# A change to a kernel

A Trainium2 kernel in raw Bass. Each change is traced through the code before it is run; then its result is given, and at the end why.

## The inputs

From the reference program:

~~~python
kernel_name = 'mk_adj_resnorm_d1_adj_r2_bd391c'
_drawn_inputs = setup_inputs
def setup_inputs(seed: int=0):
    np.random.seed(seed)
    _w = jnp.asarray
    def _rec_inputs():
        import jax
        import jax.numpy as jnp
        _gk = jax.random.key(seed)
        x = -0.0004039 + 1 * jax.random.normal(jax.random.fold_in(_gk, 1), (64, 128, 384), jnp.float32)
        _w = (1.0 + jnp.arange(128, dtype=jnp.float32)) ** (-0.5)
        _w = _w / _w.mean()
        _pij = jnp.clip(0.125 * _w[:, None] * _w[None, :], 0.0, 1.0)
        _a = jax.random.uniform(jax.random.fold_in(_gk, 2), (64, 128, 128)) < _pij
        _af = _a.astype(jnp.float32)
        adj = _af
        return (x, adj)
    x, adj = _rec_inputs()
    def _L0_gnn_setup():
        import jax, jax.numpy as jnp
        import numpy as np
        B, S, H, L = (32, 256, 384, 2)
        def _layer_norm(z, a, b, eps=0.001):
            mu = jnp.mean(z, axis=-1, keepdims=True)
            sigma = jnp.std(z, axis=-1, keepdims=True, ddof=1)
            return (z - mu) / (sigma + eps) * a + b
        key = jax.random.key(seed)
        ks = jax.random.split(key, 6)
        hidden_state = jax.random.normal(ks[0], (B, S, H), dtype=jnp.float32)
        adjacency_matrix = (jax.random.uniform(ks[1], (B, S, S)) < 0.2).astype(jnp.float32)
        W_left = 0.05 * jax.random.normal(ks[2], (L, H, H), dtype=jnp.float32)
        W_right = 0.05 * jax.random.normal(ks[3], (L, H, H), dtype=jnp.float32)
        W_lin = 0.05 * jax.random.normal(ks[4], (L, H, H), dtype=jnp.float32)
        b_lin = jnp.zeros((L, H), dtype=jnp.float32)
        ln_a = jnp.ones((L, H), dtype=jnp.float32)
        ln_b = jnp.zeros((L, H), dtype=jnp.float32)
        return {'hidden_state': hidden_state, 'adjacency_matrix': adjacency_matrix, 'W_left': W_left, 'W_right': W_right, 'W_lin': W_lin, 'b_lin': b_lin, 'ln_a': ln_a, 'ln_b': ln_b}
    _L0_gnn_all = _L0_gnn_setup()
    _L0_gnn_in = {k: v for k, v in _L0_gnn_all.items() if k in ('W_left', 'W_right', 'W_lin', 'b_lin', 'ln_a', 'ln_b')}
    del _L0_gnn_all
    return {'x': x, 'adj': adj, 'L0_gnn_W_left': _L0_gnn_in['W_left'], 'L0_gnn_W_right': _L0_gnn_in['W_right'], 'L0_gnn_W_lin': _L0_gnn_in['W_lin'], 'L0_gnn_b_lin': _L0_gnn_in['b_lin'], 'L0_gnn_ln_a': _L0_gnn_in['ln_a'], 'L0_gnn_ln_b': _L0_gnn_in['ln_b']}
def setup_inputs(seed=0):
    import zlib
    import numpy as np
    out = dict(_drawn_inputs(seed))
    spreads = {'L0_gnn_b_lin': (0.0, 0.1), 'L0_gnn_ln_a': (1.0, 0.2), 'L0_gnn_ln_b': (0.0, 0.1)}
    factors = {}
    for name, (base, spread) in spreads.items():
        noise = np.random.default_rng([zlib.crc32(name.encode()), seed]).standard_normal(out[name].shape)
        drawn = base * np.exp(spread * noise) if base else spread * noise
        out[name] = jnp.asarray(drawn.astype(out[name].dtype))
    for name, factor in factors.items():
        out[name] = (out[name] * factor).astype(out[name].dtype)
    return out
~~~

## The kernel

This version passes the check below. Parts that the changes do not touch are left out, as marked.

~~~python
from contextlib import ExitStack
from math import sqrt
import concourse.bass as bass
from concourse import mybir
ALU = mybir.AluOpType
ACT = mybir.ActivationFunctionType
F32 = mybir.dt.float32
F32R = mybir.dt.float32r
P = 128
def gnn_resnorm_kernel(nc, x, adj, w_left, w_right, w_lin, b_lin, ln_a, ln_b, out):
    B, S, H = x.shape
    L = w_left.shape[0]
    G = 4
    KC = H // P
    NO = 2 * KC
    PAIRS = B // G // 2
    HV = H + 2
    assert S == P and L == 2 and B % (2 * G) == 0
    SCALE = 1.0 / sqrt(H)
    BESSEL = sqrt(H / (H - 1))
    x_g = x.rearrange("(g q) s h -> g s q h", q=G)
    adj_g = adj.rearrange("(g q) s t -> g s q t", q=G)
    out_g = out.rearrange("(g q) s h -> g s q h", q=G)
    with ExitStack() as ctx:
        def sb(name, shape, dt=F32):
            return ctx.enter_context(nc.sbuf_tensor(name, shape, dt))
        def sem(name):
            return ctx.enter_context(nc.semaphore(name))
        w_hi = [[sb(f"w{d}{l}_hi", [P, KC, H], F32R) for d in "LR"] for l in range(L)]
        w_lo = [[sb(f"w{d}{l}_lo", [P, KC, H], F32R) for d in "LR"] for l in range(L)]
        wlin_hi = [sb(f"wlinT{l}_hi", [P, KC, H], F32R) for l in range(L)]
        wlin_lo = [sb(f"wlinT{l}_lo", [P, KC, H], F32R) for l in range(L)]
# ... lines 33 to 43 left out
        h_full = sb("h_full", [P, 2, G * P])
        adjT = [sb(f"adjT{s}", [P, G, P]) for s in range(2)]
        mask = [sb(f"mask{s}", [P, G, 2, P]) for s in range(2)]
        adj_in = [sb(f"adj_in{s}", [P, G, P]) for s in range(2)]
        x_in = [sb(f"x_in{s}", [P, G, H]) for s in range(2)]
        x_res = sb("x_res", [P, G, H])
        c_sb = [sb(f"c_sb{i}", [P, G, HV]) for i in range(2)]
        y_out = sb("y_out", [P, G, H])
        b_bc = sb("b_bc", [P, L, H])
        a1_bc = sb("a1_bc", [P, H])
        b1_bc = sb("b1_bc", [P, H])
# ... lines 55 to 57 left out
        side_of = sb("side_of", [P, 2, P])
        half = sb("half", [P, G])
        mhalf = sb("mhalf", [P, G])
# ... lines 61 to 69 left out
        fvar = sb("fvar", [P, G])
        rstd = sb("rstd", [P, G])
        def bank(name):
            return ctx.enter_context(nc.psum_tensor(name, [P, 512], F32))
        ps_v = [bank(f"ps_v{i}") for i in range(2)]
        ps_n = [bank(f"ps_n{i}") for i in range(2)]
        ps_u = [bank(f"ps_u{i}") for i in range(2)]
        ps_c = bank("ps_c")
        ps_t = bank("ps_t")
        d_x = [sem(f"d_x{s}") for s in range(2)]
        d_adj = [sem(f"d_adj{s}") for s in range(2)]
        d_xres = sem("d_xres")
        d_out = sem("d_out")
# ... lines 83 to 88 left out
        pe_w = sem("pe_w")
        act_whi = sem("act_whi")
        dve_wlo = sem("dve_wlo")
# ... lines 92 to 94 left out
        pe_n = sem("pe_n")
        pe_u = sem("pe_u")
        pe_c = sem("pe_c")
        act_h = sem("act_h")
        act_thi = sem("act_thi")
        act_at = sem("act_at")
        act_vhi = sem("act_vhi")
        act_nhi = sem("act_nhi")
        act_exp = sem("act_exp")
        act_ehi = sem("act_ehi")
        act_c = sem("act_c")
        act_norm = sem("act_norm")
        dve_tlo = sem("dve_tlo")
        dve_vb = sem("dve_vb")
        dve_nlo = sem("dve_nlo")
        dve_um = sem("dve_um")
# ... lines 111 to 120 left out
        dve_fvar = sem("dve_fvar")
# ... lines 122 to 126 left out
        pool_rstd = sem("pool_rstd")
        pool_za = sem("pool_za")
        pool_z = sem("pool_z")
        pool_mask = sem("pool_mask")
        def need(eng, s, n):
            if not isinstance(n, int) or n > 0:
                eng.wait_ge(s, n)
        def run(eng, step):
            step(-1, 3, False, True, False, False)
            for u in range(4):
                step(0, u, True, True, u > 0, False)
            with eng.Fori(1, PAIRS - 1) as pair:
                for u in range(4):
                    step(pair, u, True, True, True, u < 2)
            for u in range(4):
                step(PAIRS - 1, u, True, u < 3, True, u < 2)
            step(PAIRS, 0, False, False, True, True)
            step(PAIRS, 1, False, False, False, True)
        block = ctx.enter_context(nc.Block())
        @block.sync
        def _(sp):
# ... lines 148 to 150 left out
            def load_w(i):
                sp.dma_start(stage[i], w_src[i].rearrange("(c p) h -> p c h", p=P)).then_inc(d_w[i], 16)
# ... lines 153 to 171 left out
            def step(pair, u, this, after, before, before2):
                slot = u % 2
                if this and after and u == 0:
                    need(sp, pe_t, 3 * (4 * pair + 1))
                    sp.dma_start(x_in[0][:, :, :], x_g[2 * pair + 2]).then_inc(d_x[0], 16)
                    need(sp, pool_mask, 2 * (2 * pair + 1))
                    sp.dma_start(adj_in[0][:, :, :], adj_g[2 * pair + 2]).then_inc(d_adj[0], 16)
                pair_at = pair if isinstance(pair, int) else sp.snap(2 * pair)
                if before2:
                    need(sp, dve_y, 4 * (2 * (pair - 1) + slot + 1))
                if before2 and u == 0:
                    sp.dma_start(x_res[:, :, :], x_g[2 * pair - 1]).then_inc(d_xres, 16)
                if this and u == 1:
                    if isinstance(pair, int) and pair == 0:
                        sp.wait_ge(dve_wlo, 9)
                    sp.dma_start(x_res[:, :, :], x_g[2 * pair if isinstance(pair, int) else pair_at])\
                        .then_inc(d_xres, 16)
                if this and after and u == 0 or this and after and u == 1:
                    if u == 1:
                        need(sp, pe_t, 3 * (4 * pair + 2))
                        sp.dma_start(x_in[1][:, :, :], x_g[2 * pair + 3]).then_inc(d_x[1], 16)
                        need(sp, pool_mask, 2 * (2 * pair + 2))
                        sp.dma_start(adj_in[1][:, :, :], adj_g[2 * pair + 3]).then_inc(d_adj[1], 16)
                if before2:
                    need(sp, dve_out, 4 * (2 * (pair - 1) + slot + 1))
                    sp.dma_start(out_g[2 * (pair - 1) + slot], y_out[:, :, :]).then_inc(d_out, 16)
            def last_pair(pair, u, this, after, before, before2):
                if isinstance(pair, int) and pair == PAIRS - 1:
                    if u == 0:
                        step(pair, 0, False, False, before, before2)
                    elif u == 1:
                        sp.wait_ge(dve_y, 4 * (2 * (pair - 1) + 2))
                        sp.dma_start(x_res[:, :, :], x_g[2 * pair]).then_inc(d_xres, 16)
                        sp.wait_ge(dve_out, 4 * (2 * (pair - 1) + 2))
                        sp.dma_start(out_g[2 * (pair - 1) + 1], y_out[:, :, :]).then_inc(d_out, 16)
                else:
                    step(pair, u, this, after, before, before2)
# ... lines 209 to 211 left out
        def _(pe):
            def product3(dst, parts, first, last):
                s_hi, s_lo, m_hi, m_lo = parts
                nc.tensor.matmul(dst, s_hi, m_hi, start=first, stop=False)
                nc.tensor.matmul(dst, s_hi, m_lo, start=False, stop=False)
                return nc.tensor.matmul(dst, s_lo, m_hi, start=False, stop=last)
            def wlin_transposes(l, stage):
                pe.wait_ge(d_w[3 * l], 16)
                for c in range(KC):
                    if l > 0 or c > 0:
                        pe.wait_ge(dve_wlo, 5 * l + c)
                    for o in range(KC):
                        last = nc.tensor.transpose(ps_c[:, o * P:(o + 1) * P],
                                                   stage[:, o, c * P:(c + 1) * P], ident[:, :])
                    last.then_inc(pe_w, 1)
            def step(pair, u, this, after, before, before2):
                k = 4 * pair + u
# ... lines 229 to 231 left out
                def values(q):
                    if q == 0:
                        need(pe, dve_tlo, 3 * (k + 1))
                    need(pe, dve_vb, 4 * k + q - 1)
                    for c in range(KC):
                        last = product3(ps_v[q % 2][:, 0:H],
                                        (hT_hi[hb][:, c, q, :], hT_lo[hb][:, c, q, :],
                                         wlin_hi[layer][:, c, :], wlin_lo[layer][:, c, :]),
                                        c == 0, c == KC - 1)
                    last.then_inc(pe_v, 1)
                def projection(o):
                    ch, side = divmod(o, 2)
                    need(pe, dve_nlo, 6 * k + o - 1)
                    for c in range(KC):
                        last = product3(ps_n[o % 2][:, :],
                                        (w_hi[layer][side][:, c, ch * P:(ch + 1) * P],
                                         w_lo[layer][side][:, c, ch * P:(ch + 1) * P],
                                         hT_hi[hb][:, c, :, :], hT_lo[hb][:, c, :, :]),
                                        c == 0, c == KC - 1)
                    last.then_inc(pe_n, 1)
                def scores(q):
                    if q == 0:
                        need(pe, dve_nlo, 6 * (k + 1))
                    if q % 2 == 0:
                        need(pe, dve_um, 2 * (k - 1) + q // 2 + 1)
                    for c in range(KC):
                        last = product3(ps_u[q // 2][:, (q % 2) * 256:(q % 2) * 256 + 256],
                                        (hT_hi[hb][:, c, q, :], hT_lo[hb][:, c, q, :],
                                         n_hi[:, c, q, :, :], n_lo[:, c, q, :, :]),
                                        c == 0, c == KC - 1)
                    if q % 2:
                        last.then_inc(pe_u, 1)
                def context(q):
                    need(pe, pool_elo, 2 * (k - 1) + q // 2 + 1)
                    need(pe, pool_vlo, 4 * (k - 1) + q + 1)
                    need(pe, act_vhi, 4 * (k - 1) + q + 1)
                    need(pe, act_c, 4 * (k - 1) + q)
                    product3(ps_c[:, 0:HV], (e_hi[:, q, :], e_lo[:, q, :], v_hi[pb][:, q, :],
                                             v_lo[pb][:, q, :]), True, True).then_inc(pe_c, 1)
                def transposes(c):
                    if u in (0, 3):
                        tp = pair + (u == 3)
                        src = x_in[pb]
                        if c == 0:
                            need(pe, d_x[pb], 16 * (tp + 1))
                    else:
                        src = c_sb[pb]
                        if c == 0:
                            need(pe, act_norm, 4 * k)
                    if c:
                        if u in (0, 3):
                            need(pe, dve_tlo, 3 * (k + 1) + c)
                        else:
                            need(pe, act_h, 3 * (2 * pair + u - 1) + c)
                    elif u == 0:
                        need(pe, act_at, 2 * pair + 1)
                    elif u == 1:
                        need(pe, act_at, 2 * pair + 2)
                    elif u == 2:
                        need(pe, act_h, 3 * (2 * pair + 1))
                    else:
                        need(pe, act_h, 3 * (2 * pair + 2))
                    for q in range(G):
                        last = nc.tensor.transpose(ps_t[:, q * P:(q + 1) * P],
                                                   src[:, q, c * P:(c + 1) * P], ident[:, :])
                    last.then_inc(pe_t, 1)
                def adj_transposes():
                    if u in (0, 3):
                        tp = pair + (u == 3)
                        need(pe, d_adj[pb], 16 * (tp + 1))
                        need(pe, dve_tlo, 3 * (k + 2))
                        for q in range(G):
                            last = nc.tensor.transpose(ps_t[:, q * P:(q + 1) * P],
                                                       adj_in[pb][:, q, :], ident[:, :])
                        last.then_inc(pe_at, 1)
                if first_unit:
                    pe.wait_ge(dve_wlo, 5)
                if this:
                    values(0)
                    values(1)
                    values(2)
                if before:
                    context(0)
                if this:
                    values(3)
                if before:
                    context(1)
                if this:
                    projection(0)
                if before:
                    context(2)
                if this:
                    projection(1)
                if before:
                    context(3)
                if this:
                    for o in range(2, NO):
                        projection(o)
                if first_unit:
                    wlin_transposes(1, x_res)
                for q in range(G):
                    if after and q < KC:
                        transposes(q)
                    if after and q == KC:
                        adj_transposes()
                    if this:
                        scores(q)
            pe.wait_ge(ident_ready, 1)
            wlin_transposes(0, c_sb[0])
            run(pe, step)
        @block.scalar
        def _(act):
            def split_hi(piece_out, piece_in):
                nc.scalar.activation(piece_out, piece_in, ACT.Copy).then_inc(act_whi, 1)
            def wlin_hi_parts(l):
                for c in range(KC):
                    act.wait_ge(pe_w, KC * l + c + 1)
                    split_hi(wlin_hi[l][:, c, :], ps_c[:, 0:H])
            def w_hi_parts(l, stage):
                for side in range(2):
                    act.wait_ge(d_w[3 * l + 1 + side], 16)
                    split_hi(w_hi[l][side][:, :, :], stage[side])
            def step(pair, u, this, after, before, before2):
# ... lines 355 to 357 left out
                def exponent(p):
                    need(act, dve_us, 2 * (k - 1) + p + 1)
                    nc.scalar.activation(ex[:, p], ex[:, p], ACT.Exp, scale=SCALE).then_inc(act_exp, 1)
                def e_high(p):
                    need(act, pool_e, 2 * (k - 1) + p + 1)
                    need(act, pe_c, 4 * (k - 2) + 2 * p + 2)
                    nc.scalar.activation(e_hi[:, 2 * p:2 * p + 2, :], ex[:, p], ACT.Copy)\
                        .then_inc(act_ehi, 1)
                def v_high(q):
                    need(act, dve_vb, 4 * k + q + 1)
                    need(act, pe_c, 4 * (k - 2) + q + 1)
                    nc.scalar.activation(v_hi[hb][:, q, 0:H], vb[:, q % 2, :], ACT.Copy)\
                        .then_inc(act_vhi, 1)
                def c_copy(q):
                    need(act, pe_c, 4 * (k - 1) + q + 1)
                    if u in (0, 3):
                        pass
                    nc.scalar.activation(c_sb[pb][:, q, :], ps_c[:, 0:HV], ACT.Copy).then_inc(act_c, 1)
                def n_high(o):
                    ch, side = divmod(o, 2)
                    need(act, pe_n, 6 * k + o + 1)
                    need(act, pe_u, 2 * k)
                    nc.scalar.activation(n_hi[:, ch, :, side, :],
                                         ps_n[o % 2][:, :].rearrange("p (q i) -> p q i", q=G),
                                         ACT.Copy).then_inc(act_nhi, 1)
                def normalize(q):
                    if q == 0:
                        need(act, dve_shift, k)
                    nc.scalar.activation(c_sb[pb][:, q, 0:H], c_sb[pb][:, q, 0:H], ACT.Identity,
                                         bias=shift[:, q:q + 1], scale=gain[:, q:q + 1])\
                        .then_inc(act_norm, 1)
                def h_high(c):
                    need(act, pe_t, 3 * (k + 1) + c + 1)
                    hi = hT_hi[pb][:, c, :, :]
                    if u in (0, 3):
                        nc.scalar.activation(hi, ps_t[:, :].rearrange("p (q i) -> p q i", q=G), ACT.Copy)\
                            .then_inc(act_thi, 1)
                        return
                    n = 3 * (2 * pair + u - 1) + c + 1
                    need(act, dve_tlo, 3 * (k + 1) + c - 1)
                    nc.scalar.activation(h_full[:, c % 2, :], ps_t[:, :], ACT.Relu,
                                         bias=b0_col[:, c:c + 1], scale=a0_col[:, c:c + 1])\
                        .then_inc(act_h, 1)
                    need(act, act_h, n)
                    nc.scalar.activation(hi, h_full[:, c % 2, :].rearrange("p (q i) -> p q i", q=G),
                                         ACT.Copy).then_inc(act_thi, 1)
                def adj_copy():
                    if u in (0, 3):
                        tp = pair + (u == 3)
                        need(act, pe_at, 2 * tp + pb + 1)
                        need(act, pool_e, 2 * k)
                        nc.scalar.activation(adjT[pb][:, :, :],
                                             ps_t[:, :].rearrange("p (q i) -> p q i", q=G), ACT.Copy)\
                            .then_inc(act_at, 1)
                if before:
                    exponent(0)
                if this:
                    v_high(0)
# ... lines 416 to 421 left out
                    e_high(1)
                if this:
                    v_high(2)
                if before:
                    c_copy(0)
                if this:
                    v_high(3)
                if before:
                    c_copy(1)
                if this:
                    n_high(0)
                if before:
                    c_copy(2)
                if this:
                    n_high(1)
                if before:
                    c_copy(3)
                if this:
                    n_high(2)
                    n_high(3)
                if before:
                    for q in range(G):
                        normalize(q)
# ... lines 445 to 452 left out
                        h_high(c)
                    adj_copy()
            act.wait_ge(d_small, 16 * 5)
            wlin_hi_parts(0)
            w_hi_parts(0, [c_sb[1][:, 0:KC, 0:H], y_out[:, 0:KC, :]])
            run(act, step)
        @block.vector
        def _(dve):
            def split_lo(n, piece_out, whole, piece_hi):
                dve.wait_ge(act_whi, n)
                nc.vector.tensor_tensor(piece_out, whole, piece_hi.bitcast(F32), ALU.subtract)\
                    .then_inc(dve_wlo, 1)
            def weight_lo_parts(l, stage):
                for c in range(KC):
                    split_lo(5 * l + c + 1, wlin_lo[l][:, c, :], ps_c[:, 0:H], wlin_hi[l][:, c, :])
                for side in range(2):
                    split_lo(5 * l + 4 + side, w_lo[l][side][:, :, :], stage[side],
                             w_hi[l][side][:, :, :])
            def step(pair, u, this, after, before, before2):
# ... lines 472 to 476 left out
                def masked(p):
                    need(dve, pe_u, 2 * (k - 1) + p + 1)
                    if p == 0 and u in (1, 2):
                        need(dve, pool_mask, 2 * (2 * pair + u))
                    nc.vector.tensor_tensor(um[:, p].rearrange("p q s i -> p (q s i)"), ps_u[p][:, :],
                                            mask[pb][:, 2 * p:2 * p + 2].rearrange("p q s i -> p (q s i)"),
                                            ALU.mult).then_inc(dve_um, 1)
                    need(dve, dve_um, 2 * (k - 1) + p + 1)
                    need(dve, pool_elo, 2 * (k - 2) + p + 1)
                    nc.vector.tensor_tensor(ex[:, p], um[:, p, :, 0, :], um[:, p, :, 1, :],
                                            ALU.add).then_inc(dve_us, 1)
                def v_bias(q):
                    need(dve, pe_v, 4 * k + q + 1)
                    need(dve, pool_vlo, 4 * k + q - 1)
                    need(dve, act_vhi, 4 * k + q - 1)
                    nc.vector.tensor_tensor(vb[:, q % 2, :], ps_v[q % 2][:, 0:H], b_bc[:, layer, :],
                                            ALU.add).then_inc(dve_vb, 1)
                def n_low(o):
                    ch, side = divmod(o, 2)
                    need(dve, act_nhi, 6 * k + o + 1)
                    nc.vector.tensor_tensor(n_lo[:, ch, :, side, :],
                                            ps_n[o % 2][:, :].rearrange("p (q i) -> p q i", q=G),
                                            n_hi[:, ch, :, side, :].bitcast(F32),
                                            ALU.subtract).then_inc(dve_nlo, 1)
                def stats(q):
                    need(dve, act_c, 4 * (k - 1) + q + 1)
                    nc.vector.bn_stats(bn[:, q, :], c_sb[pb][:, q, 0:H]).then_inc(dve_bn, 1)
                def aggregate():
                    need(dve, dve_bn, 4 * k)
                    need(dve, dve_den2, k - 1)
                    nc.vector.tensor_scalar(den[:, :], c_sb[pb][:, :, H], 1e-10, 1e-3, ALU.add, ALU.mult)\
                        .then_inc(dve_den, 1)
                    for q in range(G):
                        nc.vector.bn_aggr(mv[:, q, :], bn[:, q, :]).then_inc(dve_mv, 1)
                def layernorm_scalars():
                    need(dve, pool_std, k)
                    need(dve, dve_den, k)
                    nc.vector.scalar_tensor_tensor(den2[:, :], std[:, :], BESSEL, den[:, :],
                                                   ALU.mult, ALU.add).then_inc(dve_den2, 1)
                    need(dve, dve_den2, k)
                    need(dve, act_norm, 4 * (k - 1))
                    nc.vector.reciprocal(gain[:, :], den2[:, :]).then_inc(dve_gain, 1)
                    need(dve, dve_gain, k)
                    nc.vector.scalar_tensor_tensor(shift[:, :], mv[:, :, 0], -1.0, gain[:, :],
                                                   ALU.mult, ALU.mult).then_inc(dve_shift, 1)
                def residual(q):
                    if q == 0:
                        need(dve, d_xres, 16 * (j + 1))
                    need(dve, pool_z, 4 * j + q + 1)
                    nc.vector.scalar_tensor_tensor(c_sb[hb][:, q, 0:H], c_sb[hb][:, q, 0:H], 0.0,
                                                   x_res[:, q, :], ALU.max, ALU.add).then_inc(dve_y, 1)
                    need(dve, dve_y, 4 * j + q + 1)
                    nc.vector.bn_stats(fbn[:, q, :], c_sb[hb][:, q, 0:H]).then_inc(dve_fbn, 1)
                def final_scalars():
                    for q in range(G):
                        nc.vector.bn_aggr(fmv[:, q, :], fbn[:, q, :]).then_inc(dve_fmv, 1)
                    need(dve, dve_fmv, 4 * (j + 1))
                    nc.vector.tensor_scalar(fvar[:, :], fmv[:, :, 1], 1e-5, None, ALU.add)\
                        .then_inc(dve_fvar, 1)
                def final_apply(q):
                    if q == 0:
                        need(dve, pool_rstd, j + 1)
                        need(dve, d_out, 16 * j)
                    nc.vector.tensor_scalar(y_out[:, q, :], c_sb[hb][:, q, 0:H], fmv[:, q, 0:1],
                                            rstd[:, q:q + 1], ALU.subtract, ALU.mult)\
                        .then_inc(dve_out, 1)
                def h_low(c):
                    need(dve, act_thi, 3 * (k + 1) + c + 1)
                    src = ps_t[:, :] if u in (0, 3) else h_full[:, c % 2, :]
                    nc.vector.tensor_tensor(hT_lo[pb][:, c, :, :], src.rearrange("p (q i) -> p q i", q=G),
                                            hT_hi[pb][:, c, :, :].bitcast(F32),
                                            ALU.subtract).then_inc(dve_tlo, 1)
                if before:
                    masked(0)
                if this:
                    v_bias(0)
                if before:
                    masked(1)
                if this:
                    for q in range(1, G):
                        v_bias(q)
                if before:
                    stats(0)
                if this:
                    n_low(0)
                if before:
                    stats(1)
                    stats(2)
                if this:
                    n_low(1)
                if before:
                    stats(3)
                    aggregate()
                if this:
                    n_low(2)
                if before:
                    layernorm_scalars()
                if before2:
                    residual(0)
                if this:
                    n_low(3)
                if before2:
                    residual(1)
                    residual(2)
                if this:
                    n_low(4)
                if before2:
                    residual(3)
                    need(dve, dve_fbn, 4 * (j + 1))
                if this:
                    n_low(5)
                if before2:
                    final_scalars()
                    final_apply(0)
                    final_apply(1)
                if first_unit:
                    weight_lo_parts(1, [c_sb[1][:, 0:KC, 0:H], y_out[:, 0:KC, :]])
                for c in range(KC):
                    if after:
                        h_low(c)
                if before2:
                    final_apply(2)
                    final_apply(3)
            nc.vector.memset(half[:, :], 0.5)
            nc.vector.memset(mhalf[:, :], -0.5)
            for i in range(2):
                nc.vector.memset(v_hi[i][:, :, H:HV].bitcast(F32), 1.0)
                last = nc.vector.memset(v_lo[i][:, :, H:HV].bitcast(F32), 0.0)
            last.then_inc(dve_const, 1)
            dve.wait_ge(d_small, 16 * 5)
            weight_lo_parts(0, [c_sb[1][:, 0:KC, 0:H], y_out[:, 0:KC, :]])
            run(dve, step)
        @block.gpsimd
        def _(pool):
            def step(pair, u, this, after, before, before2):
                k = 4 * pair + u
                hb, pb = u % 2, (u + 1) % 2
                j = 2 * (pair - 1) + u % 2
                i = 2 * pair + (u - 3) if u == 3 else 2 * pair - 1
                def times_adj(p):
                    need(pool, act_exp, 2 * (k - 1) + p + 1)
                    nc.gpsimd.tensor_tensor(ex[:, p], ex[:, p], adjT[pb][:, 2 * p:2 * p + 2, :], ALU.mult)\
                        .then_inc(pool_e, 1)
                def e_low(p):
                    need(pool, act_ehi, 2 * (k - 1) + p + 1)
                    need(pool, pe_c, 4 * (k - 2) + 2 * p + 2)
                    nc.gpsimd.tensor_tensor(e_lo[:, 2 * p:2 * p + 2, :], ex[:, p],
                                            e_hi[:, 2 * p:2 * p + 2, :].bitcast(F32), ALU.subtract)\
                        .then_inc(pool_elo, 1)
                def v_low(q):
                    need(pool, act_vhi, 4 * k + q + 1)
                    nc.gpsimd.tensor_tensor(v_lo[hb][:, q, 0:H], vb[:, q % 2, :],
                                            v_hi[hb][:, q, 0:H].bitcast(F32), ALU.subtract)\
                        .then_inc(pool_vlo, 1)
                if before:
                    times_adj(0)
                if this:
                    v_low(0)
                if before:
                    e_low(0)
                    times_adj(1)
                if this:
                    v_low(1)
                if before:
                    e_low(1)
                if this:
                    v_low(2)
                    v_low(3)
                if before:
                    need(pool, dve_mv, 4 * k)
                    nc.gpsimd.tensor_tensor(std[:, :], mv[:, :, 1], half[:, :], ALU.pow)\
                        .then_inc(pool_std, 1)
                if before and u in (0, 3):
                    for q in range(G):
                        need(pool, act_norm, 4 * (k - 1) + q + 1)
                        z = c_sb[pb][:, q, 0:H]
                        nc.gpsimd.tensor_tensor(z, z, a1_bc[:, :], ALU.mult).then_inc(pool_za, 1)
                        need(pool, pool_za, 4 * i + q + 1)
                        nc.gpsimd.tensor_tensor(z, z, b1_bc[:, :], ALU.add).then_inc(pool_z, 1)
                        if q == 0 and before2:
                            rstd_of(j)
                elif before2:
                    rstd_of(j)
                if after and u in (0, 3):
                    tp = pair + (u == 3)
                    need(pool, act_at, 2 * tp + pb + 1)
                    need(pool, dve_um, 2 * k)
                    for side, a in enumerate((adjT[pb], adj_in[pb])):
                        tri = side_of[:, side:side + 1, :].to_broadcast([P, G, P])
                        nc.gpsimd.tensor_tensor(mask[pb][:, :, side, :], a[:, :, :], tri, ALU.mult)\
                            .then_inc(pool_mask, 1)
            def rstd_of(j):
                need(pool, dve_fvar, j + 1)
                nc.gpsimd.tensor_tensor(rstd[:, :], fvar[:, :], mhalf[:, :], ALU.pow).then_inc(pool_rstd, 1)
            nc.gpsimd.memset(ident[:, :], 0.0).then_inc(ident0, 1)
            pool.wait_ge(ident0, 1)
            nc.gpsimd.affine_select(out=ident[:, :], in_=ident[:, :], compare_op=ALU.not_equal, fill=1.0,
                                    base=0, pattern=[[-1, P]], channel_multiplier=1).then_inc(ident_ready, 1)
            nc.gpsimd.memset(side_of[:, :, :], 1.0).then_inc(ident0, 1)
            pool.wait_ge(ident0, 2)
            nc.gpsimd.affine_select(out=side_of[:, 0, :], in_=side_of[:, 0, :], pattern=[[-1, P]],
                                    compare_op=ALU.is_ge, fill=0.0, base=0, channel_multiplier=1)\
                .then_inc(tri_ready, 1)
            nc.gpsimd.affine_select(out=side_of[:, 1, :], in_=side_of[:, 1, :], pattern=[[1, P]],
                                    compare_op=ALU.is_gt, fill=0.0, base=0, channel_multiplier=-1)\
                .then_inc(tri_ready, 1)
            pool.wait_ge(tri_ready, 2)
            pool.wait_ge(dve_const, 1)
            pool.wait_ge(d_small, 16 * 5)
            run(pool, step)
_INS = ["x", "adj", "L0_gnn_W_left", "L0_gnn_W_right", "L0_gnn_W_lin", "L0_gnn_b_lin", "L0_gnn_ln_a",
        "L0_gnn_ln_b"]
def kernel(**inputs):
# ... lines 690 to 695 left out
    for name in _INS:
        a = _np.ascontiguousarray(inputs[name])
        arrays[f"in_{name}_dram"] = a
        args.append(nc.dram_tensor(f"in_{name}_dram", a.shape, _mybir.dt.from_np(a.dtype),
                                   kind="ExternalInput").ap())
    out_shape = tuple(inputs["x"].shape)
    args.append(nc.dram_tensor("out_0_dram", out_shape, _mybir.dt.float32, kind="ExternalOutput").ap())
# ... lines 703 to 706 left out
~~~

## The check

Each version is built for the chip and then run in the instruction-level simulator with its race detector on. The run must end, and the outputs must be finite and agree with the reference within bounds. A version can fail by a data race, a semaphore race, a deadlock, NaN or inf, wrong values, a read of memory that it has not written, or a refusal by the build. The simulator fills memory that was never written with NaN and refuses most reads of bytes that still belong to an earlier tile.

## Change 1, to the kernel above

~~~diff
--- before.py
+++ after.py
@@ -76,6 +76,8 @@
         ps_u = [bank(f"ps_u{i}") for i in range(2)]
         ps_c = bank("ps_c")
         ps_t = bank("ps_t")
+        t_bank = [ps_t, ps_c, ps_t]
+        wlin_bank = [ps_c, ps_n[0], ps_n[1]]
         d_x = [sem(f"d_x{s}") for s in range(2)]
         d_adj = [sem(f"d_adj{s}") for s in range(2)]
         d_xres = sem("d_xres")
@@ -218,10 +220,10 @@
             def wlin_transposes(l, stage):
                 pe.wait_ge(d_w[3 * l], 16)
                 for c in range(KC):
-                    if l > 0 or c > 0:
-                        pe.wait_ge(dve_wlo, 5 * l + c)
+                    if l == 0 and c == 0:
+                        pe.wait_ge(act_at, 1)
                     for o in range(KC):
-                        last = nc.tensor.transpose(ps_c[:, o * P:(o + 1) * P],
+                        last = nc.tensor.transpose(wlin_bank[c][:, o * P:(o + 1) * P],
                                                    stage[:, o, c * P:(c + 1) * P], ident[:, :])
                     last.then_inc(pe_w, 1)
             def step(pair, u, this, after, before, before2):
@@ -249,23 +251,24 @@
                                          hT_hi[hb][:, c, :, :], hT_lo[hb][:, c, :, :]),
                                         c == 0, c == KC - 1)
                     last.then_inc(pe_n, 1)
-                def scores(q):
-                    if q == 0:
-                        need(pe, dve_nlo, 6 * (k + 1))
-                    if q % 2 == 0:
+                def scores(q, chunks):
+                    need(pe, dve_nlo, 6 * k + 2 * chunks[-1] + 2)
+                    if q % 2 == 0 and chunks[0] == 0:
                         need(pe, dve_um, 2 * (k - 1) + q // 2 + 1)
-                    for c in range(KC):
+                    for c in chunks:
                         last = product3(ps_u[q // 2][:, (q % 2) * 256:(q % 2) * 256 + 256],
                                         (hT_hi[hb][:, c, q, :], hT_lo[hb][:, c, q, :],
                                          n_hi[:, c, q, :, :], n_lo[:, c, q, :, :]),
                                         c == 0, c == KC - 1)
-                    if q % 2:
+                    if q % 2 and chunks[-1] == KC - 1:
                         last.then_inc(pe_u, 1)
                 def context(q):
                     need(pe, pool_elo, 2 * (k - 1) + q // 2 + 1)
                     need(pe, pool_vlo, 4 * (k - 1) + q + 1)
                     need(pe, act_vhi, 4 * (k - 1) + q + 1)
                     need(pe, act_c, 4 * (k - 1) + q)
+                    if q == 0 and this and u < 2:
+                        need(pe, act_at, 2 * pair + u + 1)
                     product3(ps_c[:, 0:HV], (e_hi[:, q, :], e_lo[:, q, :], v_hi[pb][:, q, :],
                                              v_lo[pb][:, q, :]), True, True).then_inc(pe_c, 1)
                 def transposes(c):
@@ -278,66 +281,67 @@
                         src = c_sb[pb]
                         if c == 0:
                             need(pe, act_norm, 4 * k)
-                    if c:
-                        if u in (0, 3):
-                            need(pe, dve_tlo, 3 * (k + 1) + c)
-                        else:
-                            need(pe, act_h, 3 * (2 * pair + u - 1) + c)
-                    elif u == 0:
-                        need(pe, act_at, 2 * pair + 1)
-                    elif u == 1:
-                        need(pe, act_at, 2 * pair + 2)
-                    elif u == 2:
-                        need(pe, act_h, 3 * (2 * pair + 1))
-                    else:
-                        need(pe, act_h, 3 * (2 * pair + 2))
+                    if c == 1:
+                        need(pe, act_c, 4 * k)
+                        if first_unit:
+                            pe.wait_ge(dve_wlo, 6)
+                    if c == 2 and u in (0, 3):
+                        need(pe, dve_tlo, 3 * (k + 1) + 1)
+                    if c == 2 and u in (1, 2):
+                        need(pe, act_h, 3 * (2 * pair + u - 1) + 1)
                     for q in range(G):
-                        last = nc.tensor.transpose(ps_t[:, q * P:(q + 1) * P],
+                        last = nc.tensor.transpose(t_bank[c][:, q * P:(q + 1) * P],
                                                    src[:, q, c * P:(c + 1) * P], ident[:, :])
                     last.then_inc(pe_t, 1)
                 def adj_transposes():
                     if u in (0, 3):
                         tp = pair + (u == 3)
                         need(pe, d_adj[pb], 16 * (tp + 1))
-                        need(pe, dve_tlo, 3 * (k + 2))
+                        need(pe, dve_tlo, 3 * (k + 1) + 2)
                         for q in range(G):
-                            last = nc.tensor.transpose(ps_t[:, q * P:(q + 1) * P],
+                            last = nc.tensor.transpose(ps_c[:, q * P:(q + 1) * P],
                                                        adj_in[pb][:, q, :], ident[:, :])
                         last.then_inc(pe_at, 1)
                 if first_unit:
+                    wlin_transposes(0, c_sb[0])
                     pe.wait_ge(dve_wlo, 5)
                 if this:
                     values(0)
                     values(1)
                     values(2)
+                    projection(0)
                 if before:
                     context(0)
                 if this:
                     values(3)
-                if before:
-                    context(1)
-                if this:
-                    projection(0)
-                if before:
-                    context(2)
-                if this:
-                    projection(1)
-                if before:
-                    context(3)
-                if this:
-                    for o in range(2, NO):
-                        projection(o)
+                for q in range(1, G):
+                    if before:
+                        context(q)
+                    if this:
+                        projection(q)
+                if this:
+                    projection(4)
+                    projection(5)
                 if first_unit:
                     wlin_transposes(1, x_res)
-                for q in range(G):
-                    if after and q < KC:
-                        transposes(q)
-                    if after and q == KC:
-                        adj_transposes()
-                    if this:
-                        scores(q)
+                if this:
+                    scores(0, (0, 1))
+                    scores(2, (0, 1))
+                if after:
+                    transposes(0)
+                    transposes(1)
+                if this:
+                    scores(0, (2,))
+                    scores(2, (2,))
+                if after:
+                    transposes(2)
+                if this:
+                    scores(1, (0, 1, 2))
+                if after:
+                    adj_transposes()
+                if this:
+                    scores(3, (0, 1, 2))
             pe.wait_ge(ident_ready, 1)
-            wlin_transposes(0, c_sb[0])
             run(pe, step)
         @block.scalar
         def _(act):
@@ -346,7 +350,7 @@
             def wlin_hi_parts(l):
                 for c in range(KC):
                     act.wait_ge(pe_w, KC * l + c + 1)
-                    split_hi(wlin_hi[l][:, c, :], ps_c[:, 0:H])
+                    split_hi(wlin_hi[l][:, c, :], wlin_bank[c][:, 0:H])
             def w_hi_parts(l, stage):
                 for side in range(2):
                     act.wait_ge(d_w[3 * l + 1 + side], 16)
@@ -370,8 +374,6 @@
                         .then_inc(act_vhi, 1)
                 def c_copy(q):
                     need(act, pe_c, 4 * (k - 1) + q + 1)
-                    if u in (0, 3):
-                        pass
                     nc.scalar.activation(c_sb[pb][:, q, :], ps_c[:, 0:HV], ACT.Copy).then_inc(act_c, 1)
                 def n_high(o):
                     ch, side = divmod(o, 2)
@@ -390,12 +392,12 @@
                     need(act, pe_t, 3 * (k + 1) + c + 1)
                     hi = hT_hi[pb][:, c, :, :]
                     if u in (0, 3):
-                        nc.scalar.activation(hi, ps_t[:, :].rearrange("p (q i) -> p q i", q=G), ACT.Copy)\
+                        nc.scalar.activation(hi, t_bank[c][:, :].rearrange("p (q i) -> p q i", q=G), ACT.Copy)\
                             .then_inc(act_thi, 1)
                         return
                     n = 3 * (2 * pair + u - 1) + c + 1
                     need(act, dve_tlo, 3 * (k + 1) + c - 1)
-                    nc.scalar.activation(h_full[:, c % 2, :], ps_t[:, :], ACT.Relu,
+                    nc.scalar.activation(h_full[:, c % 2, :], t_bank[c][:, :], ACT.Relu,
                                          bias=b0_col[:, c:c + 1], scale=a0_col[:, c:c + 1])\
                         .then_inc(act_h, 1)
                     need(act, act_h, n)
@@ -407,8 +409,11 @@
                         need(act, pe_at, 2 * tp + pb + 1)
                         need(act, pool_e, 2 * k)
                         nc.scalar.activation(adjT[pb][:, :, :],
-                                             ps_t[:, :].rearrange("p (q i) -> p q i", q=G), ACT.Copy)\
+                                             ps_c[:, :].rearrange("p (q i) -> p q i", q=G), ACT.Copy)\
                             .then_inc(act_at, 1)
+                if first_unit:
+                    wlin_hi_parts(0)
+                    w_hi_parts(0, [c_sb[1][:, 0:KC, 0:H], y_out[:, 0:KC, :]])
                 if before:
                     exponent(0)
                 if this:
@@ -422,23 +427,16 @@
                     e_high(1)
                 if this:
                     v_high(2)
+                    n_high(0)
                 if before:
                     c_copy(0)
                 if this:
                     v_high(3)
-                if before:
-                    c_copy(1)
-                if this:
-                    n_high(0)
-                if before:
-                    c_copy(2)
-                if this:
-                    n_high(1)
-                if before:
-                    c_copy(3)
-                if this:
-                    n_high(2)
-                    n_high(3)
+                for q in range(1, G):
+                    if before:
+                        c_copy(q)
+                    if this:
+                        n_high(q)
                 if before:
                     for q in range(G):
                         normalize(q)
@@ -453,8 +451,6 @@
                         h_high(c)
                     adj_copy()
             act.wait_ge(d_small, 16 * 5)
-            wlin_hi_parts(0)
-            w_hi_parts(0, [c_sb[1][:, 0:KC, 0:H], y_out[:, 0:KC, :]])
             run(act, step)
         @block.vector
         def _(dve):
@@ -464,7 +460,7 @@
                     .then_inc(dve_wlo, 1)
             def weight_lo_parts(l, stage):
                 for c in range(KC):
-                    split_lo(5 * l + c + 1, wlin_lo[l][:, c, :], ps_c[:, 0:H], wlin_hi[l][:, c, :])
+                    split_lo(5 * l + c + 1, wlin_lo[l][:, c, :], wlin_bank[c][:, 0:H], wlin_hi[l][:, c, :])
                 for side in range(2):
                     split_lo(5 * l + 4 + side, w_lo[l][side][:, :, :], stage[side],
                              w_hi[l][side][:, :, :])
@@ -542,10 +538,12 @@
                         .then_inc(dve_out, 1)
                 def h_low(c):
                     need(dve, act_thi, 3 * (k + 1) + c + 1)
-                    src = ps_t[:, :] if u in (0, 3) else h_full[:, c % 2, :]
+                    src = t_bank[c][:, :] if u in (0, 3) else h_full[:, c % 2, :]
                     nc.vector.tensor_tensor(hT_lo[pb][:, c, :, :], src.rearrange("p (q i) -> p q i", q=G),
                                             hT_hi[pb][:, c, :, :].bitcast(F32),
                                             ALU.subtract).then_inc(dve_tlo, 1)
+                if first_unit:
+                    weight_lo_parts(0, [c_sb[1][:, 0:KC, 0:H], y_out[:, 0:KC, :]])
                 if before:
                     masked(0)
                 if this:
@@ -553,47 +551,51 @@
                 if before:
                     masked(1)
                 if this:
-                    for q in range(1, G):
-                        v_bias(q)
+                    v_bias(1)
+                    v_bias(2)
+                    n_low(0)
                 if before:
                     stats(0)
                 if this:
-                    n_low(0)
+                    v_bias(3)
                 if before:
                     stats(1)
+                if this:
+                    n_low(1)
+                if before:
                     stats(2)
                 if this:
-                    n_low(1)
+                    n_low(2)
                 if before:
                     stats(3)
                     aggregate()
                 if this:
-                    n_low(2)
+                    n_low(3)
                 if before:
                     layernorm_scalars()
                 if before2:
                     residual(0)
-                if this:
-                    n_low(3)
-                if before2:
                     residual(1)
+                if this:
+                    n_low(4)
+                if before2:
                     residual(2)
-                if this:
-                    n_low(4)
-                if before2:
                     residual(3)
                     need(dve, dve_fbn, 4 * (j + 1))
                 if this:
                     n_low(5)
                 if before2:
                     final_scalars()
+                if first_unit:
+                    weight_lo_parts(1, [c_sb[1][:, 0:KC, 0:H], y_out[:, 0:KC, :]])
+                if after:
+                    h_low(0)
+                    h_low(1)
+                if before2:
                     final_apply(0)
                     final_apply(1)
-                if first_unit:
-                    weight_lo_parts(1, [c_sb[1][:, 0:KC, 0:H], y_out[:, 0:KC, :]])
-                for c in range(KC):
-                    if after:
-                        h_low(c)
+                if after:
+                    h_low(2)
                 if before2:
                     final_apply(2)
                     final_apply(3)
@@ -604,7 +606,6 @@
                 last = nc.vector.memset(v_lo[i][:, :, H:HV].bitcast(F32), 0.0)
             last.then_inc(dve_const, 1)
             dve.wait_ge(d_small, 16 * 5)
-            weight_lo_parts(0, [c_sb[1][:, 0:KC, 0:H], y_out[:, 0:KC, :]])
             run(dve, step)
         @block.gpsimd
         def _(pool):
@@ -642,32 +643,34 @@
                 if this:
                     v_low(2)
                     v_low(3)
+                if before2:
+                    affine(hb, j, k - 2, 2)
+                    affine(hb, j, k - 2, 3)
                 if before:
                     need(pool, dve_mv, 4 * k)
                     nc.gpsimd.tensor_tensor(std[:, :], mv[:, :, 1], half[:, :], ALU.pow)\
                         .then_inc(pool_std, 1)
+                if this and u < 2:
+                    need(pool, act_at, 2 * pair + u + 1)
+                    need(pool, dve_um, 2 * (k - 1))
+                    for side, a in enumerate((adjT[hb], adj_in[hb])):
+                        tri = side_of[:, side:side + 1, :].to_broadcast([P, G, P])
+                        nc.gpsimd.tensor_tensor(mask[hb][:, :, side, :], a[:, :, :], tri, ALU.mult)\
+                            .then_inc(pool_mask, 1)
                 if before and u in (0, 3):
-                    for q in range(G):
-                        need(pool, act_norm, 4 * (k - 1) + q + 1)
-                        z = c_sb[pb][:, q, 0:H]
-                        nc.gpsimd.tensor_tensor(z, z, a1_bc[:, :], ALU.mult).then_inc(pool_za, 1)
-                        need(pool, pool_za, 4 * i + q + 1)
-                        nc.gpsimd.tensor_tensor(z, z, b1_bc[:, :], ALU.add).then_inc(pool_z, 1)
-                        if q == 0 and before2:
-                            rstd_of(j)
-                elif before2:
-                    rstd_of(j)
-                if after and u in (0, 3):
-                    tp = pair + (u == 3)
-                    need(pool, act_at, 2 * tp + pb + 1)
-                    need(pool, dve_um, 2 * k)
-                    for side, a in enumerate((adjT[pb], adj_in[pb])):
-                        tri = side_of[:, side:side + 1, :].to_broadcast([P, G, P])
-                        nc.gpsimd.tensor_tensor(mask[pb][:, :, side, :], a[:, :, :], tri, ALU.mult)\
-                            .then_inc(pool_mask, 1)
-            def rstd_of(j):
-                need(pool, dve_fvar, j + 1)
-                nc.gpsimd.tensor_tensor(rstd[:, :], fvar[:, :], mhalf[:, :], ALU.pow).then_inc(pool_rstd, 1)
+                    affine(pb, i, k - 1, 0)
+                if before2:
+                    need(pool, dve_fvar, j + 1)
+                    nc.gpsimd.tensor_tensor(rstd[:, :], fvar[:, :], mhalf[:, :], ALU.pow)\
+                        .then_inc(pool_rstd, 1)
+                if before and u in (0, 3):
+                    affine(pb, i, k - 1, 1)
+            def affine(buf, group, unit, q):
+                need(pool, act_norm, 4 * unit + q + 1)
+                z = c_sb[buf][:, q, 0:H]
+                nc.gpsimd.tensor_tensor(z, z, a1_bc[:, :], ALU.mult).then_inc(pool_za, 1)
+                need(pool, pool_za, 4 * group + q + 1)
+                nc.gpsimd.tensor_tensor(z, z, b1_bc[:, :], ALU.add).then_inc(pool_z, 1)
             nc.gpsimd.memset(ident[:, :], 0.0).then_inc(ident0, 1)
             pool.wait_ge(ident0, 1)
             nc.gpsimd.affine_select(out=ident[:, :], in_=ident[:, :], compare_op=ALU.not_equal, fill=1.0,
~~~

### Trace

1. The diff in order.
   - Setup: `t_bank = [ps_t, ps_c, ps_t]` and `wlin_bank = [ps_c, ps_n[0], ps_n[1]]`. No new memory.
   - PE `wlin_transposes`: per-chunk wait on `dve_wlo` removed, `act_at >= 1` added for l=0, c=0; destination is `wlin_bank[c]`.
   - PE `scores(q, chunks)`: split by chunk. `context`: `act_at` wait added at q=0. `transposes`: c=1 goes to `ps_c` with waits on `act_c` and `dve_wlo`. `adj_transposes`: goes to `ps_c`.
   - PE order: `wlin_transposes(0)` in the first unit, projection 0 before context 0, scores order 0, 2, 1, 3.
   - ACT: reads `wlin_bank`, `t_bank`, `ps_c`; layer-0 weight splits move into the first unit; `n_high` earlier.
   - DVE: the same bank names, splits moved, `v_bias`/`n_low`/`residual`/`h_low` reordered.
   - Pool: masks made one step later on `hb`; `affine` split over two steps.

2. Prologue, step(-1, 3): k=-1, pb=0. `transposes(0)` fills `ps_t`; `transposes(1)` fills `ps_c` with `act_c` need -4, skipped. `transposes(2)` waits `dve_tlo >= 1`, so the readers of `ps_t` are done. `adj_transposes` waits `dve_tlo >= 2`, so the readers of `ps_c` are done. ACT `adj_copy` gives `act_at` 1. Then `wlin_transposes(0)` waits `act_at >= 1` before `ps_c`. Its other two banks are unused so far. That start is ordered.

3. Can the later start of the layer-0 weights hang? PE now needs x before W_lin is processed. If SP's omitted load lines waited on `dve_wlo` before issuing x, a cycle would exist. Those lines are left out (part of `sync`), so nothing is claimed there. Among the printed engines, ACT finishes prologue `h_high` and `adj_copy`, then splits weights; DVE finishes `h_low`, then waits `act_whi` 1 to 5; PE waits `dve_wlo >= 5`. No cycle is printed.

4. First unit, k=0, `this` true, `before` false. After `dve_wlo >= 5`, both `ps_n` banks are free of layer-0 W_lin. `projection(0)` writes `ps_n[0]`, and so on alternately. `need(pe, dve_nlo, 6 * k + o - 1)`: projection 4 waits 3 (n_low 0 to 2 done) and writes `ps_n[0]`; projection 5 waits 4 (n_low 0 to 3 done) and writes `ps_n[1]`.

5. Next on PE: `if first_unit: wlin_transposes(1, x_res)`. It waits `d_w[3] >= 16`, a weight load. With l=1 the only other wait, `if l == 0 and c == 0`, does not apply. c=0 writes `ps_c`, whose layer-0 readers finished by `dve_wlo >= 5`. c=1 writes `ps_n[0][:, 0:384]`, and c=2 writes `ps_n[1][:, 0:384]`.

6. Who still reads these banks? `n_high(4)` and `n_low(4)` read `ps_n[0]`, finished only at `dve_nlo` 5. `n_high(5)` and `n_low(5)` read `ps_n[1]`, finished only at `dve_nlo` 6. PE has waited for 4. Could the load's semaphore imply the missing counts? Its destination is `x_res`, whose previous contents have nothing to do with `n_low(4)` or `n_low(5)`. The old code needed no such wait, since it wrote only `ps_c`; the removed `pe.wait_ge(dve_wlo, 5 * l + c)` went with that bank.

7. Could a later wait close it? `scores(0, (0, 1))` waits only `dve_nlo >= 4`, and `scores(0, (2,))` waits 6, both after the transposes. Could the reader be held to run before? `n_high(5)` waits `pe_n >= 6`, raised by the last matmul of projection 5. Six short transposes for c=0 and c=1 follow, then those of c=2 into the same bank. ACT must read all 512 columns, and DVE then reads them again after `act_nhi`. Nothing makes PE stay out. The Trainium skill, "PSUM — Partial Sum Buffer", states that a TensorE write together with a ScalarE or VectorE read on one bank and quadrant is a `PSUM_COLLISION`, not arbitrated. All four quadrants are used by both sides. The write/read pair is unordered.

8. The opposite direction: `wlin_hi_parts(1)` on ACT waits `pe_w >= 4, 5, 6`. Its place lies in omitted lines, but it cannot order PE's write after the earlier `n_low` reads, since PE waits on nothing from it.

9. Remaining PE waits. At k=0 `transposes(1)` waits `dve_wlo >= 6`, the low split of layer-1 chunk 0 in `ps_c`: closed. Middle trip, pair=1, u=0, k=4: `values(0)` waits `dve_tlo >= 15`, covering h_low of unit 3's step; `context(0)` waits `act_at >= 3`, the adjacency copy from `ps_c`; `transposes(1)` waits `act_c >= 16`, all four context copies. At u=2 `values(0)` again covers `ps_c`'s transpose readers. In step(PAIRS, 0) the previous step had `after` false, so `ps_c` holds no transpose.

10. Scores: `ps_u[0]` holds q=0 and q=1. Group 0 starts with chunks 0, 1 and closes with chunk 2 before `scores(1, ...)` starts, so one start does not break an open group. Group 2 sits in `ps_u[1]` and closes before group 3. `pe_u` still rises twice, for p=0 then p=1.

11. Masks: Pool at pair=1, u=0 writes `mask[0]`, waiting `act_at >= 3` and `dve_um >= 6`; the last reader, unit 2's masking in step 3, reaches `dve_um` 6. DVE at u=1 waits `pool_mask >= 6`, which Pool reaches in step u=0. Closed both ways.

12. Affine: pieces 0 and 1 run in one step, 2 and 3 in the next with `k - 2`, so `act_norm` needs match. `residual(2)` in that next step waits `pool_z` 4j+3; Pool's affine 2, 3 precede its wait on `dve_mv` and need only finished normalizations. No cycle.

13. Weighing. Many moved accesses carry their counts, but the layer-1 W_lin transposes into `ps_n[0]` and `ps_n[1]` lack `dve_nlo` 5 and 6. This happens in the first full unit on every run, the `ps_n[1]` case with hardly any time between producer and overwriter. Wrong projection values would follow, but the unordered PSUM access is met first. The unseen SP order leaves a small chance of a hang. The forecast is a data race.

Verdict before the run: it fails with a data race (chance of passing: 3 in 100).

### Result

The version failed with a data race.

~~~text
PsumBankConflict: PSUM bank conflict (core 0): Activation READ(ps_n0) and the earlier PE WRITE(ps_n0) both use PSUM bank 2, partitions 0-31, and nothing orders them: the earlier instruction is PE instruction #121 and engine Activation is only synchronized with PE instructions through #106.
Prior Instruction I-324 :  PE Matmult out=[dt.float32@ps_n0_set+256:[[512, 128], [1, 128]]] in=[dt.float32@ident_set:[[128, 128], [1, 128]], dt.float32@x_res_set+896:[[1536, 128], [1, 128]]] start_tensor_calc=True stop_tensor_calc=True is_transpose=True tile_size=(128, 128) tile_position=(0, 0)  update:S[pe_w]++1
Current Instruction I-2729 : ACT Activation wait:S[pe_n]>=5 out=[dt.float32r@n_hi_set+2048:[[3072, 128], [256, 4], [1, 128]]] in=[dt.float32@ps_n0_set:[[512, 128], [1, 512]], 0, 1, 0] func=ActivationFunctionType.Copy  update:S[act_nhi]++1
~~~

## Trying a fix

Step 6 found this fault. PE #121, `I-324`, is the last chunk-1 transpose of `wlin_transposes(1, x_res)`; the Activation read waiting `pe_n>=5` is `n_high(4)` on `ps_n0`. PE must wait for `dve_nlo` 5 there, and for 6 before chunk 2 overwrites `ps_n[1]`.

~~~diff
--- before.py
+++ after.py
@@ -223,4 +223,6 @@
                     if l == 0 and c == 0:
                         pe.wait_ge(act_at, 1)
+                    if l > 0 and c > 0:
+                        pe.wait_ge(dve_nlo, 4 + c)
                     for o in range(KC):
                         last = nc.tensor.transpose(wlin_bank[c][:, o * P:(o + 1) * P],
~~~

Counts 5 and 6 come from `n_low(4)` and `n_low(5)`, each after its ACT read, so both banks are free before the transposes. DVE issues both before `weight_lo_parts(1)`. Reuse by projection 0 of the next unit follows `values(0)`, whose `dve_tlo >= 6` covers the weight splits. A cycle would need left-out ACT lines to split layer-1 weights before `n_high(5)`, which is unlikely. A hidden second fault is the larger risk; a pass is expected. Chance of passing: 88 in 100.

The patched version passed the check.

The pass confirms that `dve_nlo` 5 and 6 give the missing order; the patched version was not run on a chip. The patch cures the fault with one wait per bank. It keeps `wlin_bank` and the rest of the change. In the first full unit PE now stops at these transposes until `n_low(4)` and then `n_low(5)` are done, so what follows on PE, `scores(0, (0, 1))` included, comes after `dve_nlo` 6 too. The forecast's remark on a cycle rests on left-out ACT lines.

## Why change 1 failed

A TensorE write into a PSUM bank must be ordered, by its own wait or by an earlier one, after the last earlier read of the data that it replaces, by ACT and DVE alike. Here PE had only `dve_nlo` 4, which covers neither `n_low(4)` nor `n_low(5)`. Before the change the W_lin transposes wrote only `ps_c`, so no projection bank was at stake. The Trainium skill, "PSUM — Partial Sum Buffer", says a TensorE write meeting a ScalarE read in one bank and quadrant raises an error and spoils data. Even without overlap in time, a write landing first replaces the projection.

The trace in hindsight. The forecast was right. Steps 5 to 7 decided it, and they hold. Step 3 left SP's load order open and step 8 left the place of `wlin_hi_parts(1)` open, because both lie in omitted lines. The patched version, which touches neither, ran to its end, which settles the hang doubt for the simulator. Its pass also agrees with the closures in steps 9 to 12 on `ps_c`, scores, masks and affine pieces.

To carry over. When a one-time setup write is moved to another PSUM bank, list that bank's last readers at every call of the setup, the later-layer call included, and find the writer's wait that covers the final count of those readers.
